# A change to a kernel

A Trainium2 kernel in raw Bass. Each change is traced through the code before it is run; then its result is given, and at the end why.

## The inputs

From the reference program:

~~~python
kernel_name = 'mk_macaron_d1_jaxref_r4_be4fd2'
~~~

The reference program's inputs, by name, type and shape:

~~~text
L0_attn_x: float32 [2, 4096, 256]
L0_attn_Wq: float32 [256, 256]
L0_attn_Wk: float32 [256, 256]
L0_attn_Wv: float32 [256, 256]
L0_attn_Wb: float32 [256, 4]
L0_attn_conv_q_w: float32 [256, 1, 4]
L0_attn_conv_k_w: float32 [256, 1, 4]
L0_attn_conv_v_w: float32 [256, 1, 4]
L0_attn_rms_w: float32 [64]
L0_attn_Wo: float32 [256, 256]
L0_ffn_gate_w: float32 [256, 8]
L0_ffn_w1: float32 [8, 256, 128]
L0_ffn_w2: float32 [8, 128, 256]
L0_ffn_w3: float32 [8, 256, 128]
~~~

## The kernel

This version passes the check below. Parts that the changes do not touch are left out, as marked.

~~~python
from contextlib import ExitStack
import concourse.bass as bass
from concourse import mybir
P = 128
B, L, DM = 2, 4096, 256
NT = B * L // P
KC = DM // P
E, HF = 8, 128
TPB = 4
TB = TPB * P
H, D, KW = 4, 64, 4
PR = H // 2
NB = NT // TPB
GB = 8
NG = NT // GB
NTP = NT + E
# ... lines 17 to 30 left out
def wait(eng, sem, value):
    if not (isinstance(value, int) and value <= 0):
# ... lines 33 to 67 left out
def ffn(nc, name, src, rows1, rows2, sums, kept, fresh, first_stage):
    ctx = ExitStack()
    with ctx:
        def sb(n, shape, dt=F32):
            return ctx.enter_context(nc.sbuf_tensor(f"{name}_{n}", shape, dt))
        def sem(n):
            return kept.semaphore(f"{name}_{n}")
# ... lines 75 to 81 left out
        before = sb("before", [P, P])
# ... lines 83 to 133 left out
        rows = sb("rows", [P, 2, NTP])
# ... lines 135 to 159 left out
        both = pt("both", [P, 2, KC, TB])
# ... lines 161 to 184 left out
        NORM, PICK, ROWS = 4, 13, 6
# ... lines 186 to 193 left out
        def table_row(k, which, engine, most):
            _, got = nc.values_load_multi_w_load_instructions(
                tab[0:1, which, TPB * k:TPB * (k + 1)], engines=[engine], min_val=0, max_val=most,
                skip_runtime_bounds_check_because="the table holds sums of at most seven ones, and rows of the lists")
            return got
        @block.sync
        def _(sp):
# ... lines 201 to 237 left out
            for r in range(2):
                _, ends = nc.values_load_multi_w_load_instructions(
                    fill[0:1, r * E:(r + 1) * E], engines=[mybir.EngineType.SP], min_val=0,
                    max_val=NROWS - 2 * P,
                    skip_runtime_bounds_check_because="a list's end lies in its own part of the rows")
# ... lines 243 to 260 left out
        def _(pe):
# ... lines 262 to 287 left out
            def positions(m):
                pe.wait_ge(mask_ready, m + 1)
                pe.wait_ge(colsum_ready, 1)
                wait(pe, row_part, ROWS * m)
# ... lines 292 to 361 left out
            for start, end in HALVES:
# ... lines 363 to 365 left out
                for k in range(start, end):
# ... lines 367 to 371 left out
                    if k + 2 < end:
                        turn_rows(k + 2)
                    of = now
                down(end - 1, of)
        @block.vector
        def _(dve):
# ... lines 378 to 458 left out
            def places(m):
                n = ROWS * m
# ... lines 461 to 474 left out
            def tile_table():
                end = nextrow[:, NG % 2] if first_stage else kept.ends[:]
                if first_stage:
                    dve.wait_ge(row_part, ROWS * NG)
                dve.tensor_copy(fill[:], end.rearrange("p r e -> p (r e)")).then_inc(tab_ready, 1)
                dve.tensor_tensor(count[:], end, first_row[:], ALU.subtract).then_inc(table, 1)
# ... lines 481 to 503 left out
                dve.tensor_reduce(rows[:], skipped, AX.X, ALU.add).then_inc(table, 1)
# ... lines 505 to 508 left out
                dve.tensor_tensor(rows[:], tile_row[:], rows[:], ALU.add).then_inc(table, 1)
                dve.wait_ge(table, 14)
                dve.tensor_tensor(tab[:, 1, :].rearrange("p (r t) -> p r t", r=2), rows[:],
# ... lines 512 to 574 left out
            for start, end in HALVES:
# ... lines 576 to 579 left out
                for k in range(start, end):
# ... lines 581 to 584 left out
                    if k + 2 < end:
# ... lines 586 to 589 left out
                results(end - 1)
        @block.scalar
        def _(act):
# ... lines 593 to 645 left out
            for start, end in HALVES:
# ... lines 647 to 651 left out
                for k in range(start, end):
                    silu(k)
                    high_hidden(k)
                    if k + 2 < end:
                        high_part(k + 2)
                    if k + 3 < end:
# ... lines 658 to 661 left out
        def _(pool):
# ... lines 663 to 669 left out
            def scatter(m):
                pool.wait_ge(row_part, ROWS * (m + 1))
# ... lines 672 to 726 left out
def attention(nc, name, src, dst, rows1, n_dram, i_dram, r_dram, kept, fresh):
    ctx = ExitStack()
    NS = L // P
# ... lines 730 to 733 left out
    with ctx:
        def sb(n, shape, dt=F32):
            return ctx.enter_context(nc.sbuf_tensor(f"{name}_{n}", shape, dt))
        def sem(n):
            return kept.semaphore(f"{name}_{n}")
# ... lines 739 to 803 left out
        before = sb("before", [P, P])
# ... lines 805 to 869 left out
        (gT_done, gT_ready, glg_done, glg_read, gstats_part, gmv_ready, gvar_ready, grstd_ready, gnorm_part, gpick,
         gmask_ready, gexp_ready, gscl_part, gscl_ready, gpos_done, grow_part, grow_made, xg_loaded, gscattered) = (
            sem(n) for n in ("gT_done", "gT_ready", "glg_done", "glg_read", "gstats_part", "gmv_ready", "gvar_ready",
                             "grstd_ready", "gnorm_part", "gpick", "gmask_ready", "gexp_ready", "gscl_part",
                             "gscl_ready", "gpos_done", "grow_part", "grow_made", "xg_loaded", "gscattered"))
        block = ctx.enter_context(nc.Block())
        x_v = src.rearrange("(s n p) d -> n p s d", s=2, p=P)
        x2_v = dst.rearrange("(s n c p) d -> n s p c d", s=2, c=4, p=P)
        o_v = dst.rearrange("(s n p) d -> n p s d", s=2, p=P)
        TERMS = [(0, 0), (0, 1), (1, 0)]
        SOLVE = 2 * SB - 2
        R16 = 16 * 6
        ZEROED = 10
        NORM, PICK, ROWS = 4, 13, 6
        def after(f):
            m, par, turn = f
            return m + 1, (par + 1) % 4, turn + par % 2
        def steps_of(eng, body):
            def go(i, c, f, g, t, s, u, v):
                body(*(((4 * i + c + d), (c + d) % 4, 2 * i + (c + d) // 2) if on else None
                       for d, on in ((3, f), (2, g), (1, t), (0, s), (-1, u))),
                     ((i - 1 if c > 0 else i - 2), c) if v else None)
            for c in range(1, 4):
                go(-1, c, True, c > 1, c > 2, False, False, False)
            for i in range(2):
                for c in range(4):
                    go(i, c, True, True, True, True, i + c > 0, i > 0 and c > 0)
            with eng.Fori(2, NS // 4 - 1) as i:
                for c in range(4):
                    go(i, c, True, True, True, True, True, True)
# ... lines 900 to 906 stand in the diff
            def hold(sem, value):
                wait(sp, sem, value)
                pass_by(sp, passed)
            def load_residual(st):
                m, par, _ = st
                hold(stored, 16 * (m - 1))
                hold(gT_done, m - 1)
                hold(gmv_ready, m - 1)
                sp.dma_start(xres[:, par % 2], x_v[m]).then_inc(res_loaded, 16)
            def store_result(st):
                m, par, _ = st
                hold(y_read, m + 1)
                sp.dma_start(o_v[m], xres[:, par % 2]).then_inc(stored, 16)
            def load_batch(v):
                n = v[0]
                hold(stored, 64 * (n + 1))
                hold(gscattered, 16 * GB * n)
                for s in range(2):
                    sp.dma_start(xg[:, s:GB:2, 0:DM], x2_v[n, s]).then_inc(xg_loaded, 16)
            def spread_blocks(g):
                m, par, _ = g
                for s in range(2):
                    hold(gram_read[s], PR * (m + 1))
                for b in range(NBK):
                    a = slice(b * SB, (b + 1) * SB)
                    sp.dma_start(n_dram[b].rearrange("g r c -> r g c"),
                                 nn[a, par % 2].rearrange("p s h t -> p (s h) t")[:, :, a]).then_inc(blocks_out, 16)
            def take_blocks(g):
                m = g[0]
# ... lines 936 to 970 left out
            hold(stored, 16 * NS)
            hold(gscattered, 16 * NT)
        @block.tensor
        def _(pe):
# ... lines 975 to 1040 left out
            def first_products16(t):
                m, par, _ = t
                pe.wait_ge(r16_ready, R16 * (m + 1))
                for s in range(2):
                    pe.wait_ge(gram_read[s], min(PR * (m + 2), PR * NS) if isinstance(m, int) else PR * (m + 2))
# ... lines 1046 to 1092 left out
                    for h in range(H):
                        last = pe.matmul(tp[0:64, s, 2 * P + h * 64:2 * P + (h + 1) * 64],
                                         nn[:, par % 2, s, h, 0:64], tu[:, s, h, P // 2:],
                                         start=(h == 0), stop=True, skip_group_check=True)
                    last.then_inc(tx_done[s], 1)
            def second_products64(t):
                m, par, _ = t
                for s in range(2):
                    pe.wait_ge(tx_ready[s], m + 1)
                    pass_by(pe, passed)
                    for h in range(H):
                        last = pe.matmul(tp[0:64, s, h * 64:(h + 1) * 64], tt[0:64, s, h], x64[0:64, s, h],
                                         start=(h == 0), stop=True, skip_group_check=True)
                    last.then_inc(u64_done[s], 1)
            def column_sums():
                pe.wait_ge(g_set, 3)
                pe.wait_ge(g_loaded, 16)
                for q in range(KC):
                    last = pe.matmul(sc[:, 1, 0:E], ones[:], gws[:, q, :], start=(q == 0), stop=(q == KC - 1),
                                     skip_group_check=True)
                last.then_inc(colsum_done, 1)
            def gate_turn(u):
                m, par, _ = u
                pe.wait_ge(y_read, m + 1)
                for s in range(2):
                    pe.wait_ge(s_ready[s], m + 3 if not isinstance(m, int) else min(m + 3, NS + 1))
                pass_by(pe, passed)
                for q in range(KC):
                    for s in range(2):
# ... lines 1122 to 1131 stand in the diff
                                         start=(s == 0 and q == 0), stop=(q == KC - 1), skip_group_check=True)
                last.then_inc(glg_done, 1)
# ... lines 1134 to 1139 stand in the diff
                pe.matmul(sc[:, 1, 2 * E:a], ones[:], upto8[:, :, GB - 1:2 * GB - 1].rearrange("p r j e -> p r (j e)"),
                          start=False, stop=True, skip_group_check=True)
                pe.matmul(sc[:, 1, a:b], ones[:], upto8[:, :, 2 * GB - 1, :],
                          start=False, stop=True, skip_group_check=True).then_inc(gpos_done, 1)
            def state_in(st, v):
                m, par, _ = st
                if isinstance(m, int) and m == 0:
                    pe.wait_ge(colsum_ready, 1)
                for s in range(2):
# ... lines 1149 to 1155 stand in the diff
                                         start=(r == 0), stop=True, skip_group_check=True)
                    last.then_inc(ks_done[s], 1)
            def out_in(st):
                m, par, _ = st
                wait(pe, y_read, m)
                for s in range(2):
                    for r in range(PR):
                        pe.matmul(ob[:, s * DM + r * P:s * DM + (r + 1) * P], kq[:, par, r, s, 1, :],
                                  state[:, s, r, :], start=(s == 0 and r == 0), stop=False, skip_group_check=True)
            def mids(st):
                m, par, _ = st
                for s in range(2):
                    pe.wait_ge(r_ready[s], m + 1)
                    pe.wait_ge(tc_ready[s], m + 1)
                    for h in range(H):
                        r = h // 2
                        last = pe.matmul(sc[:, s, h * P:(h + 1) * P], tc[:, s, h, :], vn[:, par, s, r * P:(r + 1) * P],
                                         start=(h == 0), stop=True, skip_group_check=True)
                    last.then_inc(mid_done[s], 1)
            def state_out(st):
                m, par, _ = st
                for s in range(2):
                    pe.wait_ge(mid_ready[s], m + 1)
                    mm = mid[:, s].rearrange("p h (g d) -> p (h g) d", d=D)
                    for r in range(PR):
                        last = pe.matmul(sc[:, s, r * P:(r + 1) * P], ktok[:, par, s, r * P:(r + 1) * P],
                                         mm[:, 4 * r:4 * r + 4:3, :], start=(r == 0), stop=True,
                                         skip_group_check=True)
                    last.then_inc(ds_done[s], 1)
# ... lines 1185 to 1212 left out
            def body(f, g, t, s, u, v):
                if s:
                    state_in(s, v)
                if g:
                    if isinstance(g[0], int) and g[0] == 0:
# ... lines 1218 to 1230 left out
                    first_products16(t)
                if f:
                    qkv(f, 0)
                    beta_rows(f)
                if t:
                    second_products16(t)
                if f:
                    qkv(f, 1)
                if t:
                    first_products32(t)
                if s:
                    out_turn(s)
                if f:
                    qkv(f, 2)
                if t:
                    second_products32(t)
                if f:
                    beta_turn(f)
                if s:
                    state_out(s)
                if t:
                    first_products64(t)
                if s:
                    out_project(s)
                if u:
                    gate_turn(u)
                if f:
                    turn_back(f)
# ... lines 1259 to 1266 stand in the diff
            steps_of(pe, body)
        @block.vector
        def _(dve):
            def norm_stats(f):
                m, par, turn = f
                dve.wait_ge(x_loaded[par % 2], 16 * (turn + 1))
                wait(dve, xn_ready, m)
                pass_by(dve, passed)
                for s in range(2):
                    dve.bn_stats(stats[:, s, :], xin[:, par % 2, s, :]).then_inc(stats_part, 1)
                dve.wait_ge(stats_part, 2 * (m + 1))
                pass_by(dve, passed)
                for s in range(2):
                    last = dve.bn_aggr(mv[:, s, :], stats[:, s, :])
                last.then_inc(stats_ready, 1)
            def norm_in(f):
                m, par, turn = f
                dve.wait_ge(rstd_ready, m + 1)
                wait(dve, xT_done, m)
                for s in range(2):
                    last = dve.tensor_scalar(xn[:, s, :], xin[:, par % 2, s, :], mv[:, s, 0:1], rstd[:, s:s + 1],
                                             ALU.subtract, ALU.mult)
                last.then_inc(xn_ready, 1)
            def x_low(f):
                m = f[0]
                dve.wait_ge(xhi_ready, m + 1)
                dve.tensor_tensor(xlo[:].rearrange("p c t -> p (c t)"), fr[:, 0, :],
                                  xhi[:].rearrange("p c t -> p (c t)").bitcast(F32), ALU.subtract).then_inc(xlo_ready, 1)
# ... lines 1295 to 1317 left out
            def norms(f):
                m, par, _ = f
                dve.wait_ge(sq_ready, m + 1)
                wait(dve, og_ready, m - 3)
                wait(dve, cc_ready, m)
                dve.tensor_reduce(ss[:, par].rearrange("p s j h -> p (s j h)"),
                                  sq.rearrange("p s j (h d) -> p (s j h) d", d=D), AX.X, ALU.add).then_inc(ss_ready, 1)
                dve.wait_ge(ss_ready, m + 1)
                dve.reciprocal(rk[:], ss[:, par, :, 0, :]).then_inc(rk_ready, 1)
                dve.wait_ge(rk_ready, m + 1)
                dve.wait_ge(beta_ready, m + 1)
                dve.tensor_tensor(cc[:, par], beta[:], rk[:], ALU.mult).then_inc(cc_ready, 1)
# ... lines 1330 to 1412 left out
                wait(dve, oT_done, m)
                dve.tensor_tensor(on[:].rearrange("p s (h d) -> p (s h) d", d=D),
                                  ob[:].rearrange("p (g d) -> p g d", d=D),
                                  og[:].rearrange("p s h -> p (s h)").unsqueeze(2).broadcast_to([P, 2 * H, D]),
                                  ALU.mult).then_inc(on_ready, 1)
            def out_low(st):
                m = st[0]
                dve.wait_ge(othi_ready, m + 1)
                dve.tensor_tensor(otlo[:].rearrange("p r s t -> p (r s t)"), ob[:],
                                  othi[:].rearrange("p r s t -> p (r s t)").bitcast(F32), ALU.subtract)\
                   .then_inc(otlo_ready, 1)
            def residual(st):
                m, par, _ = st
                dve.wait_ge(y_done, m + 1)
                dve.wait_ge(res_loaded, 16 * (m + 1))
                x = xres[:, par % 2].rearrange("p s d -> p (s d)")
                dve.tensor_tensor(x, ob[:], x, ALU.add).then_inc(y_read, 1)
            def gate_stats(u):
                m, par, _ = u
                dve.wait_ge(y_read, m + 1)
                pass_by(dve, passed)
                for s in range(2):
                    dve.bn_stats(gstats[:, s, :], xres[:, par % 2, s, :]).then_inc(gstats_part, 1)
                dve.wait_ge(gstats_part, 2 * (m + 1))
                pass_by(dve, passed)
                for s in range(2):
                    last = dve.bn_aggr(gmv[:, par, s, :], gstats[:, s, :])
                last.then_inc(gmv_ready, 1)
# ... lines 1441 to 1447 stand in the diff
            def over(t):
                return t.unsqueeze(2).broadcast_to([P, GB, E])
            def of_tiles(t):
                return t.unsqueeze(1).broadcast_to([P, GB, E])
            def gate_norm(v):
                n = v[0]
                if isinstance(n, int) and n == 0:
                    dve.wait_ge(g_set, 6)
                    dve.wait_ge(colsum_ready, 1)
                    dve.wait_ge(zeroed, 1 + ZEROED)
                dve.wait_ge(grstd_ready, n + 1)
                pass_by(dve, passed)
                dve.tensor_tensor(gshift[:].rearrange("p (c s) -> p c s", s=2), gmv[:, :, :, 0],
                                  grstd[:].rearrange("p (c s) -> p c s", s=2), ALU.mult).then_inc(gnorm_part, 1)
                dve.wait_ge(glg_read, 4 * (n + 1))
                dve.tensor_tensor(gscaled[:], glg[:], over(grstd[:]), ALU.mult).then_inc(gnorm_part, 1)
                dve.wait_ge(gnorm_part, NORM * n + 1)
                dve.tensor_tensor(gcorr[:], over(gshift[:]), of_tiles(colsum[:]), ALU.mult).then_inc(gnorm_part, 1)
                dve.wait_ge(gnorm_part, NORM * n + 3)
                dve.tensor_tensor(gnormed[:], gscaled[:], gcorr[:], ALU.subtract).then_inc(gnorm_part, 1)
            def gate_first(v):
                n = v[0]
                k = PICK * n
                dve.wait_ge(gnorm_part, NORM * (n + 1))
                dve.tensor_reduce(lmax[:], gnormed[:], AX.X, ALU.max).then_inc(gpick, 1)
                dve.wait_ge(gpick, k + 1)
                wait(dve, gexp_ready, n)
                dve.tensor_tensor(lsub[:, :, 0:E], gnormed[:], over(lmax[:]), ALU.subtract).then_inc(gpick, 1)
                dve.wait_ge(gpick, k + 2)
                dve.scalar_tensor_tensor(first[:], lsub[:, :, 0:E], 0.0, of_tiles(rank[:]), ALU.is_ge, ALU.mult)\
                   .then_inc(gpick, 1)
                dve.wait_ge(gpick, k + 3)
                dve.tensor_reduce(rank1[:], first[:], AX.X, ALU.max).then_inc(gpick, 1)
                dve.wait_ge(gpick, k + 4)
                wait(dve, gpos_done, n)
                dve.tensor_tensor(choice[:, 0], first[:], over(rank1[:]), ALU.is_equal).then_inc(gpick, 1)
# ... lines 1484 to 1499 left out
            def gate_sums(v):
                n = v[0]
                k = PICK * n
                dve.wait_ge(gpick, k + 11)
                dve.tensor_tensor(upto2[:, :, GB:], choice, picked[:, :, GB - 1:2 * GB - 1], ALU.add).then_inc(gpick, 1)
                dve.wait_ge(gpick, k + 12)
                dve.tensor_tensor(upto4[:, :, GB:], upto2[:, :, GB:], upto2[:, :, GB - 2:2 * GB - 2], ALU.add)\
                   .then_inc(gpick, 1)
                dve.wait_ge(gpick, k + 13)
                dve.tensor_tensor(upto8[:, :, GB:], upto4[:, :, GB:], upto4[:, :, GB - 4:2 * GB - 4], ALU.add)\
                   .then_inc(gmask_ready, 1)
            def gate_scores(v):
                n = v[0]
                dve.wait_ge(gexp_ready, n + 1)
                dve.tensor_reduce(lsum[:], lexp[:, :, 0:E], AX.X, ALU.add).then_inc(gscl_part, 1)
                dve.wait_ge(gscl_part, 2 * n + 1)
                dve.reciprocal(scl[:, 0], lsum[:]).then_inc(gscl_part, 1)
                dve.wait_ge(gscl_part, 2 * n + 2)
                dve.tensor_tensor(scl[:, 1], lexp[:, :, E], scl[:, 0], ALU.mult).then_inc(gscl_ready, 1)
            def gate_row_ends(v):
                n = v[0]
                factors, addends = (xg[:, :, DM + 1 + k:DM + 5:2] for k in range(2))
                scores = scl[:].rearrange("p r j -> p j r")
                wait(dve, gscattered, 16 * GB * n)
                pass_by(dve, passed)
                dve.tensor_scalar(xg[:, :, DM], xg[:, :, DM], 4.0 * P, None, ALU.add).then_inc(grow_made, 1)
                dve.wait_ge(gscl_ready, n + 1)
                dve.tensor_tensor(factors, scores, grstd[:].unsqueeze(2).broadcast_to([P, GB, 2]), ALU.mult)\
# ... lines 1528 to 1534 stand in the diff
                wait(dve, grow_part, ROWS * n)
                dve.tensor_tensor(row[:], sc[:, 1, 2 * E:a].rearrange("p (r j e) -> p r j e", r=2, e=E),
                                  kept.ends[:].unsqueeze(2).broadcast_to([P, 2, GB, E]), ALU.add).then_inc(grow_part, 1)
# ... lines 1538 to 1543 stand in the diff
                dve.tensor_reduce(slot[:], chosen[:], AX.X, ALU.add).then_inc(grow_part, 1)
                dve.wait_ge(grow_part, ROWS * n + 4)
                wait(dve, gscattered, 16 * GB * n)
                dve.tensor_copy(slots[:], slot[:, 0]).then_inc(grow_part, 1)
                dve.tensor_copy(xg[:, :, DM + 5], slot[:, 1]).then_inc(grow_part, 1)
            def column_sums_out():
                dve.wait_ge(colsum_done, 1)
                dve.tensor_copy(colsum[:], sc[:, 1, 0:E]).then_inc(colsum_ready, 1)
            def clear_buffers():
                for s in range(2):
                    dve.memset(state[:, s], 0.0).then_inc(s_ready[s], 1)
                for buf in (mid, r16b, i16, i32, tu, r32b):
                    dve.memset(buf[:], 0.0).then_inc(zeroed, 1)
                for buf in (picked, upto2, upto4, upto8):
                    dve.memset(buf[:, :, 0:GB], 0.0).then_inc(zeroed, 1)
            norm_stats((0, 0, 0))
            norm_in((0, 0, 0))
            dve.memset(raw[:], 0.0).then_inc(zeroed, 1)
            dve.wait_ge(zeroed, 1)
            def body(f, g, t, s, u, v):
                more = f and not (isinstance(f[0], int) and f[0] + 1 >= NS)
                if g:
                    if isinstance(g[0], int) and g[0] == 0:
                        dve.wait_ge(masks, 1)
                    gram_out(g, 0)
                if f:
                    history(f)
                if s:
                    remainder(s)
                if g:
# ... lines 1574 to 1586 stand in the diff
                    first_out16(t)
                if more:
                    norm_stats(after(f))
                if t:
                    second_out16(t)
                if s:
                    out_scale(s)
                if f:
                    conv(f, 0, 1)
                    conv(f, 0, 2, 3)
                if t:
                    first_out32(t)
                if f:
                    conv(f, 1, 1, 2)
                if t:
                    second_out32(t)
                if s:
                    out_low(s)
                if f:
                    conv(f, 1, 3)
                if s:
                    state_add(s)
                if f:
                    if isinstance(f[0], int) and f[0] == 0:
                        clear_buffers()
                    betas(f)
                    conv(f, 2, 1, 2)
                    conv(f, 2, 3)
                if s:
                    residual(s)
# ... lines 1617 to 1635 stand in the diff
            steps_of(dve, body)
        @block.scalar
        def _(act):
            def load_x(f):
                m, par, _ = f
                wait(act, xn_ready, m - 1)
                pass_by(act, passed)
                act.dma_start(xin[:, par % 2], x_v[m]).then_inc(x_loaded[par % 2], 16)
            def x_high(f):
                m = f[0]
                act.wait_ge(xT_done, m + 1)
                wait(act, qkv_done, 3 * m)
                act.activation(xhi[:].rearrange("p c t -> p (c t)"), fr[:, 0, :], ACT.Copy).then_inc(xhi_ready, 1)
            def raw_out(f, j):
                m = f[0]
                act.wait_ge(qkv_done, 3 * m + j + 1)
                act.wait_ge(hist_ready, m + 1)
                act.activation(raw[:, j].rearrange("p r s t -> p (r s) t")[:, :, KW - 1:],
                               fr[:, (2, 0, 1)[j], :].rearrange("p (g t) -> p g t", t=P), ACT.Copy).then_inc(raw_ready, 1)
            def tap0(f, j):
                m = f[0]
                act.wait_ge(raw_ready, 3 * m + j + 1)
                wait(act, silu_ready, 3 * m)
                wait(act, kx_ready, 2 * m)
                wait(act, ss_ready, m)
                for r in range(PR):
                    act.activation(acc[:, j, r], raw[:, j, r, :, 0:P], ACT.Copy, scale=taps[:, j, r, 0:1])\
                       .then_inc(tap0_ready, 1)
            def beta_tanh(f):
# ... lines 1665 to 1763 left out
            def body(f, g, t, s, u, v):
                more = f and not (isinstance(f[0], int) and f[0] + 1 >= NS)
# ... lines 1766 to 1772 left out
                    mid_out(s)
                    out_squares(s)
                if f:
                    raw_out(f, 0)
                if t:
                    first_rows(t)
                if f:
                    beta_tanh(f)
                    tap0(f, 0)
                if t:
                    rows32(t)
                if f:
                    raw_out(f, 1)
                if t:
                    inverses32(t)
                if f:
                    tap0(f, 1)
                    raw_out(f, 2)
                    tap0(f, 2)
                if s:
                    out_high(s)
                if t:
                    first_out64(t)
                if f:
                    silus(f, 0)
                    silus(f, 1)
                    silus(f, 2)
                if u:
                    gate_turned(u)
# ... lines 1802 to 1808 stand in the diff
        def _(pool):
            count = [0]
            def link(ins):
                count[0] += 1
                ins.then_inc(mask_step, 1)
                pool.wait_ge(mask_step, count[0])
            def select(view, pattern, base, mult, op=ALU.is_ge, fill=0.0):
                link(pool.affine_select(out=view, in_=view, compare_op=op, fill=fill, base=base, pattern=pattern,
                                        channel_multiplier=mult))
            def inverse_std(m):
                pool.wait_ge(stats_ready, m + 1)
                wait(pool, xn_ready, m)
                pass_by(pool, passed)
                pool.tensor_scalar(var_eps[:], mv[:, :, 1], EPS, None, ALU.add).then_inc(rstd_part, 1)
                pool.wait_ge(rstd_part, m + 1)
                pool.tensor_tensor(rstd[:], var_eps[:], powers[:, 1, 0:2], ALU.pow).then_inc(rstd_ready, 1)
            def gate_pow(v):
                n = v[0]
                pool.wait_ge(gmv_ready, 4 * (n + 1))
                wait(pool, grow_made, 3 * n)
                pass_by(pool, passed)
                pool.tensor_scalar(gvar[:].rearrange("p (c s) -> p c s", s=2), gmv[:, :, :, 1], EPS, None, ALU.add)\
# ... lines 1831 to 1843 stand in the diff
            link(pool.memset(powers[:, 0, :], 0.5))
            link(pool.memset(powers[:, 1, :], -0.5))
            inverse_std(0)
            link(pool.memset(below[:], 1.0))
            select(below[:], [[-1, P]], -1, 1)
            link(pool.memset(upto[:], 1.0))
            select(upto[:], [[1, P]], 0, -1)
            for buf, edge in ((same16, 16), (same32, 32)):
                v = buf[:].rearrange("p (b t) -> p b t", t=edge)
                link(pool.memset(buf[:], 1.0))
                select(v, [[-edge, P // edge], [0, edge]], 0, 1)
                select(v, [[edge, P // edge], [0, edge]], edge - 1, -1)
            link(pool.tensor_copy(odd_even[:, 0:1], same16[:, 0:1]))
            link(pool.tensor_copy(odd_even[:, 1:2], same16[:, SB:SB + 1]))
            for b in range(2, NBK):
                k = b % 2
                link(pool.tensor_tensor(odd_even[:, k:k + 1], odd_even[:, k:k + 1], same16[:, SB * b:SB * b + 1], ALU.add))
            link(pool.memset(eye[:], 0.0))
            link(pool.affine_select(out=eye[:], in_=eye[:], compare_op=ALU.not_equal, fill=1.0, base=0,
                                    pattern=[[-1, SB], [1, SB]], channel_multiplier=0))
            pool.memset(kx[:], 0.0).then_inc(masks, 1)
            pool.wait_ge(masks, 1)
            pool.memset(ones[:], 1.0).then_inc(g_set, 1)
            pool.memset(before[:], 1.0).then_inc(g_set, 1)
            pool.wait_ge(g_set, 2)
            pool.affine_select(out=before[:], in_=before[:], compare_op=ALU.is_ge, fill=0.0, base=-1,
                               pattern=[[1, P]], channel_multiplier=-1).then_inc(g_set, 1)
            pool.iota(rank[:], [[-1, E]], base=E, channel_multiplier=0, allow_small_or_imprecise_dtypes=True)\
                .then_inc(g_set, 1)
# ... lines 1873 to 1882 left out
            def invert_blocks(g, first, end):
# ... lines 1884 to 1889 left out
                for j in range(first, end):
# ... lines 1891 to 1897 left out
                if end < SB - 1:
# ... lines 1899 to 1907 left out
                    wait(pool, mid_done[s], m - 3)
                pool.tensor_tensor(vn[:, par].rearrange("p s (h d) -> p (s h) d", d=D),
                                   vtok[:].rearrange("p (g d) -> p g d", d=D),
                                   kn[:].rearrange("p s h -> p (s h)").unsqueeze(2).broadcast_to([P, 2 * H, D]),
                                   ALU.mult).then_inc(vn_ready, 1)
            def out_factor(st):
                m, par, _ = st
                pool.wait_ge(oms_ready, m + 1)
                wait(pool, og_ready, m)
                pass_by(pool, passed)
                pool.tensor_scalar(ovar[:], oms[:], 1.0 / D, None, ALU.mult).then_inc(ovar_part, 1)
                pool.tensor_scalar(oeps[:], ss[:, par, :, 1, :], D * EPS, None, ALU.mult).then_inc(ovar_part, 1)
                pool.wait_ge(ovar_part, 2 * m + 2)
                pool.tensor_tensor(osum[:], ovar[:], oeps[:], ALU.add).then_inc(osum_ready, 1)
                pool.wait_ge(osum_ready, m + 1)
                wait(pool, on_ready, m)
                pool.tensor_tensor(og[:], osum[:], powers[:, 1, :].rearrange("p (s h) -> p s h", s=2),
                                   ALU.pow).then_inc(og_ready, 1)
            def body(f, g, t, s, u, v):
                more = f and not (isinstance(f[0], int) and f[0] + 1 >= NS)
                if v and v[1] == 1:
                    gate_pow(v)
                if s:
                    out_factor(s)
                if more:
                    inverse_std(f[0] + 1)
                if g:
                    invert_blocks(g, 1, SB // 2 - 2)
                    invert_blocks(g, SB // 2 - 2, SB - 1)
# ... lines 1937 to 1945 stand in the diff
        return nc.dram_tensor(n, shape, F32, kind="Internal").ap()
    x1, x2 = dram("x_after_first", [B * L, DM]), dram("x_after_attention", [B * L, DM])
    rows1, rows2 = dram("first_rows", [NROWS, ROW]), dram("second_rows", [NROWS, WIDE])
    n_dram, i_dram = dram("small_blocks", [8, 8, 16, 16]), dram("small_inverses", [8, 8, 16, 16])
    r_dram = dram("small_inverses_turned", [16, 8, 8, 16])
    fresh = Fresh(wq, wk, wv, wb, cq, ck, cv, rms_w, wo, gate_w, w1, w2, w3)
    flat_x, flat_out = x.rearrange("b l d -> (b l) d"), out.rearrange("b l d -> (b l) d")
    with ExitStack() as ctx:
        kept = Kept(ctx, nc)
        ffn(nc, "ffn1", flat_x, rows1, rows2, x1, kept, fresh, True)
        kept.clear_semaphores()
        attention(nc, "attn", x1, x2, rows1, n_dram, i_dram, r_dram, kept, fresh)
        kept.clear_semaphores()
        ffn(nc, "ffn2", x2, rows1, rows2, flat_out, kept, fresh, False)
_INS = ["L0_attn_x", "L0_attn_Wq", "L0_attn_Wk", "L0_attn_Wv", "L0_attn_Wb", "L0_attn_conv_q_w", "L0_attn_conv_k_w",
        "L0_attn_conv_v_w", "L0_attn_rms_w", "L0_attn_Wo", "L0_ffn_gate_w", "L0_ffn_w1", "L0_ffn_w2", "L0_ffn_w3"]
_OUTS = [((B, L, DM), "float32")]
def kernel(**inputs):
    import numpy as _np
    import concourse.bacc as _bacc
    from concourse import mybir as _mybir
    from concourse.bass_utils import run_bass_kernel_spmd as _run
    nc = _bacc.Bacc("TRN2", target_bir_lowering=False, num_devices=1)
    arrays, args = {}, []
    for name in _INS:
        a = _np.ascontiguousarray(inputs[name])
        arrays[f"in_{name}_dram"] = a
        args.append(nc.dram_tensor(f"in_{name}_dram", a.shape, _mybir.dt.from_np(a.dtype), kind="ExternalInput").ap())
    for i, (shape, dtype) in enumerate(_OUTS):
# ... lines 1975 to 1979 left out
~~~

## The check

Each version is built for the chip and then run in the instruction-level simulator with its race detector on. The run must end, and the outputs must be finite and agree with the reference within bounds. A version can fail by a data race, a semaphore race, a deadlock, NaN or inf, wrong values, a read of memory that it has not written, or a refusal by the build. The simulator fills memory that was never written with NaN and refuses most reads of bytes that still belong to an earlier tile. The race detector takes semaphore waits and drains, with what follows from them, as order. Queue order serves between TensorE's matmuls and transposes, except in the row-tile case below; on another engine it does not order a compute instruction's write after an earlier compute instruction's read, whatever the distance. It also counts as data races, when nothing orders them, two engines on one PSUM bank and 32-partition quadrant, reads included; two matmuls from different row tiles of one tiling mode into one bank and quadrant; and two Pool instructions in which different Q7 cores both read or both write the same 16 partitions, the cores being counted from each operand's start partition. A wait on an engine's compute instruction covers its earlier compute instructions. Most reads of SBUF or PSUM bytes last written under another tensor's name are refused, padding included.

## Change 1, to the kernel above

~~~diff
--- before.py
+++ after.py
@@ -900,7 +900,7 @@
             for c in range(4):
                 go(NS // 4 - 1, c, c < 1, c < 2, c < 3, True, True, True)
             go(NS // 4, 0, False, False, False, False, True, True)
-            for c in range(1, 3):
+            for c in range(1, 4):
                 go(NS // 4, c, False, False, False, False, False, True)
         @block.sync
         def _(sp):
@@ -1122,10 +1122,12 @@
                         last = pe.transpose(sc[:, 0, (2 * q + s) * P:(2 * q + s + 1) * P],
                                             xres[:, par % 2, s, q * P:(q + 1) * P], ident[:])
                 last.then_inc(gT_done, 1)
-            def gate_products(u):
+            def gate_products(u, v):
                 m = u[0]
                 pe.wait_ge(gT_ready, m + 1)
                 wait(pe, glg_read, m)
+                if v and v[1] == 0:
+                    pe.wait_ge(grow_part, ROWS * v[0] + 2)
                 for s in range(2):
                     for q in range(KC):
                         last = pe.matmul(sc[:, 1, s * E:(s + 1) * E], gT[:, q, s * P:(s + 1) * P], gws[:, q, :],
@@ -1134,6 +1136,8 @@
             def positions(v, u):
                 n = v[0]
                 pe.wait_ge(gmask_ready, n + 1)
+                if u is None:
+                    pe.wait_ge(glg_read, NS)
                 a, b = 2 * E + 2 * GB * E, 2 * E + 2 * (GB + 1) * E
                 pe.matmul(sc[:, 1, 2 * E:a], before[:], choice.rearrange("p r j e -> p r (j e)"),
                           start=u is None, stop=False, skip_group_check=True)
@@ -1149,7 +1153,7 @@
                     pe.wait_ge(s_ready[s], m + 1)
                     if s == 1:
                         wait(pe, glg_read, m - 1)
-                        if v and v[1] == 3:
+                        if v and v[1] == 0:
                             pe.wait_ge(grow_part, ROWS * v[0] + 2)
                     for r in range(PR):
                         last = pe.matmul(sc[:, s, r * P:(r + 1) * P], kq[:, par, r, s, 0, :], state[:, s, r, :],
@@ -1259,8 +1263,8 @@
                 if t:
                     second_products64(t)
                 if u:
-                    gate_products(u)
-                if v and v[1] == 2:
+                    gate_products(u, v)
+                if v and v[1] == 3:
                     positions(v, u)
                 if t and isinstance(t[0], int) and t[0] == 0:
                     column_sums()
@@ -1441,7 +1445,7 @@
             def gate_products_out(u, v):
                 m, par, _ = u
                 dve.wait_ge(glg_done, m + 1)
-                if v and v[1] == 2:
+                if v and v[1] == 3:
                     dve.wait_ge(gpos_done, v[0] + 1)
                 dve.tensor_copy(glg[:, 2 * par:2 * par + 2].rearrange("p j e -> p (j e)"), sc[:, 1, 0:2 * E])\
                    .then_inc(glg_read, 1)
@@ -1528,7 +1532,7 @@
                    .then_inc(grow_made, 1)
                 dve.scalar_tensor_tensor(addends, scores, -1.0, gshift[:].unsqueeze(2).broadcast_to([P, GB, 2]),
                                          ALU.mult, ALU.mult).then_inc(grow_made, 1)
-            def gate_places(v):
+            def gate_ends(v):
                 n = v[0]
                 a, b = 2 * E + 2 * GB * E, 2 * E + 2 * (GB + 1) * E
                 dve.wait_ge(gpos_done, n + 1)
@@ -1538,6 +1542,8 @@
                 dve.wait_ge(grow_part, ROWS * n + 1)
                 dve.tensor_tensor(kept.ends[:], kept.ends[:], sc[:, 1, a:b].rearrange("p (r e) -> p r e", r=2), ALU.add)\
                    .then_inc(grow_part, 1)
+            def gate_places(v):
+                n = v[0]
                 dve.wait_ge(grow_part, ROWS * n + 2)
                 dve.tensor_tensor(chosen[:], choice, row[:], ALU.mult).then_inc(grow_part, 1)
                 dve.wait_ge(grow_part, ROWS * n + 3)
@@ -1574,13 +1580,6 @@
                     gram_out(g, 1)
                 if f:
                     x_low(f)
-                if v and v[1] == 1:
-                    gate_norm(v)
-                    gate_first(v)
-                if v and v[1] == 2:
-                    gate_sums(v)
-                if u:
-                    gate_stats(u)
                 if s:
                     out_norm(s)
                 if t:
@@ -1617,19 +1616,27 @@
                 if t:
                     scale_inverse(t)
                 if v and v[1] == 1:
+                    gate_norm(v)
+                    gate_first(v)
+                if v and v[1] == 2:
                     gate_second(v)
+                    gate_sums(v)
+                if v and v[1] == 3:
+                    gate_scores(v)
+                    gate_row_ends(v)
+                if u:
+                    gate_stats(u)
                 if t:
                     second_out64(t)
                 if more:
                     norm_in(after(f))
-                if v and v[1] == 2:
-                    gate_scores(v)
-                    gate_row_ends(v)
-                if f:
-                    norms(f)
                 if u:
                     gate_products_out(u, v)
-                if v and v[1] == 2:
+                if v and v[1] == 3:
+                    gate_ends(v)
+                if f:
+                    norms(f)
+                if v and v[1] == 3:
                     gate_places(v)
                 if t and isinstance(t[0], int) and t[0] == 0:
                     column_sums_out()
@@ -1802,7 +1809,7 @@
                 if f:
                     lone_keys(f)
                     squares(f)
-                if v and v[1] == 1:
+                if v and v[1] == 2:
                     gate_exps(v)
             steps_of(act, body)
         @block.gpsimd
@@ -1831,13 +1838,13 @@
                     .then_inc(gvar_ready, 1)
                 pool.wait_ge(gvar_ready, n + 1)
                 pool.tensor_tensor(grstd[:], gvar[:], powers[:, 1, :], ALU.pow).then_inc(grstd_ready, 1)
-            def gate_scatter(v, rows):
+            def gate_scatter(v, first_tile, end):
                 n = v[0]
                 pool.wait_ge(grow_part, ROWS * (n + 1))
                 pool.wait_ge(grow_made, 3 * (n + 1))
                 pool.wait_ge(xg_loaded, 32 * (n + 1))
                 pass_by(pool, passed)
-                for j in rows:
+                for j in range(first_tile, end):
                     pool.indirect_dma_start(
                         out=rows1, out_offset=bass.IndirectOffsetOnAxis(ap=slots[:, j:j + 1], axis=0),
                         in_=xg[:, j, :], in_offset=None).then_inc(gscattered, 16)
@@ -1937,9 +1944,10 @@
                 if f:
                     key_norms(f)
                     values(f)
-                if v and v[1] != 1:
-                    last = isinstance(v[0], int) and v[0] == NS // 4 - 1
-                    gate_scatter(v, range(GB) if last else {2: range(2), 3: range(2, 5), 0: range(5, GB)}[v[1]])
+                if v and v[1] == 3:
+                    gate_scatter(v, 0, GB if isinstance(v[0], int) and v[0] == NS // 4 - 1 else 3)
+                if v and v[1] == 0:
+                    gate_scatter(v, 3, GB)
             steps_of(pool, body)
 def build(nc, x, wq, wk, wv, wb, cq, ck, cv, rms_w, wo, gate_w, w1, w2, w3, out):
     def dram(n, shape):
~~~

### Trace

1. The hunks in order.
   - `steps_of`: the drain gains turn (8,3), with v=(7,3) only.
   - `gate_products(u, v)`: adds a `grow_part` wait at c=0.
   - `positions`: adds a `glg_read` wait of NS when u is None.
   - `state_in`: its `grow_part` wait moves from c=3 to c=0.
   - PE `body`: `positions` moves from c=2 to c=3 (sc bank 1).
   - `gate_products_out`: its `gpos_done` wait moves to c=3.
   - `gate_places` splits into `gate_ends` (row, kept.ends) and `gate_places` (chosen, slot, slots, xg).
   - DVE `body`: `gate_norm`/`gate_first` move late in c=1, `gate_second`/`gate_sums` go to c=2, scores and row ends to c=3, `gate_stats` behind `residual`, `norms` behind `gate_products_out`.
   - ACT: `gate_exps` moves to c=2.
   - Pool: scatter takes tiles 0..2 at c=3 and 3..7 at c=0, or all eight for batch 7.

2. Turn numbers. NS=32. `go(i, c)` gives s=4i+c, u=4i+c-1, and v=(i-1,c), or (i-2,0) at c=0. v first appears at (1,1)=(0,1), then (0,2) and (0,3), and (0,0) at turn (2,0). The Fori covers i=2..6. Turn (7,0) has (5,0) and (7,1..3) have batch 6. Turn (8,0) has (6,0) with u=31, and (8,1..3) have batch 7 with u None. Each batch meets c=1,2,3,0 once, except batch 7, which lacks c=0.

3. Are all tiles scattered? Batches 0..6 send 3 at c=3 and 5 at c=0. Batch 7 meets `isinstance(v[0], int) and v[0] == NS // 4 - 1` at (8,3) and sends 8. The total is 64 tiles, so `hold(gscattered, 16 * NT)` is met. In the Fori `v[0]` is no int, so 3 are sent; at (7,3) it is 6, so 3 are sent.

4. Bank 1 of sc at turn (i,3). `gate_products` starts with `start=(s == 0 and q == 0)`, clearing the bank's bits. `positions` writes columns 16:144 and 144:160 with start=False, so first writes overwrite and the second matmul adds. The Trainium skill's PSUM page states this rule. At (8,3) `start=u is None` does the clearing, and the a:b columns then overwrite too.

5. Can a read of bank 1 meet a PE write? `gate_products_out` at c=3 waits on `gpos_done` n+1, after the last matmul of `positions`. `gate_ends` reads later on the same engine. The next PE write to bank 1 is `state_in` with s=1 at (i+1,0). There v[0]=i-1 is the same n, and it waits for `ROWS * v[0] + 2`, which row and ends supply. At (8,0) s is None, so `state_in` is absent. The bank's next writer is `gate_products(31, (6,0))`, and its new wait of 6*6+2=38 protects the ends read of (7,3). At (8,3) `positions` waits for `glg_read` 32, from `gate_products_out(31)` at (8,0). No unordered pair remains there.

6. Does `gate_stats` behind `residual` lose an order? It opens with `dve.wait_ge(y_read, m + 1)`. Formerly residual(m) came after gate_stats(m-1) on DVE, so that wait covered the earlier `bn_aggr` read of gstats. Now residual(m) precedes gate_stats(m-1) in the same turn. Another wait must cover `bn_aggr(m-1)` before `bn_stats(m)` writes gstats.
   - With f present, `norms` follows `gate_stats` and waits `ss_ready, m + 1` on its own reduce, which was issued after `bn_aggr`. That covers turns through (7,0).
   - From (7,1) to (7,2), `gate_sums` at (7,2) waits on `gpick` for instructions issued after gate_stats(28), before gate_stats(29).
   - From (7,2) to (7,3), `gate_scores` waits on `gscl_part` 2n+1 before gate_stats(30).
   - From (7,3) to (8,0), `gate_ends` waits on `grow_part` ROWS*n+1 for row, issued after bn_aggr(30). gate_stats(31) follows.

   Every consecutive pair has a covering wait.

7. gmv and xres. At (i,1) gate_stats(4i) writes gmv part 0, which batch i-1 reads. `gate_norm` comes before it and waits on `grstd_ready` n+1, after Pool's read, and on `gnorm_part` NORM*n+1, after the gshift read. `load_residual(m)` holds `gmv_ready` m-1, the stats of m-2 in the turn before s=m, so residual(m) can obtain its data without the current turn's stats. The call site of `load_residual` is left out.

8. glg at (i,1). `gate_products_out(4i)` overwrites entries that gscaled read. `gate_norm` waits on NORM*n+3, past gscaled, before issuing gnormed. That is earlier on the same queue, so the order holds.

9. Gate chain buffers. `gate_first` writes choice[:, 0] after `gpos_done` n, so PE has finished with choice and upto8 of the previous batch. DVE's own read of choice, in chosen(n-1) at the previous c=3, is covered by `gnorm_part` waits on later instructions. `gate_sums` waits `gpick` k+11..k+13 as before. `gate_exps` is largely unseen; at (i,2) it can follow `gate_second` of the same turn, and `gate_scores` at (i,3) waits `gexp_ready` n+1. lsub is guarded by `gexp_ready` n.

10. grstd, gshift, xg and slots. Pool's `gate_pow(n)` waits `grow_made` 3n, after row ends of n-1 at the previous c=3. gshift is rewritten only after the resulting `grstd_ready`. `gate_row_ends` and `gate_places` wait `gscattered` 16*GB*n, completed by Pool at (i,0), three turns earlier. Scatter waits for `grow_part` ROWS*(n+1), so all six increments have fired before slots is read.

11. Could the new order deadlock? At (i,3) DVE needs `gexp_ready` (ACT, end of (i,2)), then `glg_done` and `gpos_done`. PE `positions` needs `gmask_ready` from (i,2); `gate_products` needs `gT_ready`, and ACT's `gate_turned` precedes `lone_keys` and `squares`. `norms` now waits behind `gate_products_out`. PE's preceding steps include `turn_back(f)` and `second_products64`, whose DVE work `second_out64` still precedes. The body of `turn_back` is left out, and nothing printed makes it need `cc_ready` of the same f. Pool reaches scatter after `key_norms(f)`, and DVE's `gate_places` needs only the previous batch's scatters. No printed cycle appears.

12. Names and counts. `gate_places` no longer uses a and b; `gate_ends` defines both. grow_part counts row 1, ends 2, chosen 3, slot 4, slots 5 and xg 6, equal to ROWS. In row, kept.ends is read before ends writes it, and the wait ROWS*n+1 stands between.

13. Did the early gate block cover other DVE reuse? Its `gstats_part` wait sat before `out_norm`. Turns (-1,*) and (0,0) already lack u, and `norm_stats` carries its own `stats_part` wait soon after. The guards of `out_norm` and `first_out16` in the drain are left out.

14. Weighing. The riskiest new arrangement is gstats reuse after `y_read` stops covering `bn_aggr`. It is closed by `norms`' `ss_ready` wait and, in the drain, by the `gpick`, `gscl_part` and `grow_part` waits. The bank 1 hand-over is closed by `pe.wait_ge(grow_part, ROWS * v[0] + 2)` in both `state_in` and `gate_products`. The forecast is a pass, with residual doubt in the unseen bodies.

Verdict before the run: it passes the check (chance of passing: 80 in 100).

### Result

The version passed the check.

## Why change 1 passed

A near version failed with a data race:

~~~text
PsumBankConflict: PSUM bank conflict (core 0): PE WRITE(attn_sc) and the earlier DVE READ(attn_sc) both use PSUM bank 6, partitions 0-31, and nothing orders them: the earlier instruction is DVE instruction #2951 and engine PE is only synchronized with DVE instructions through #2949.
Prior Instruction I-19376 : DVE TensorTensor wait:S[attn_grow_part]>=37 out=[dt.float32@ends_set:[[16, 128], [1, 16]]] in=[dt.float32@ends_set:[[16, 128], [1, 16]], dt.float32@attn_sc_set+656:[[1024, 128], [1, 16]]] op=AluOpType.add  update:S[attn_grow_part]++1
[cut]
~~~

From that version to this one:

~~~diff
--- before.py
+++ after.py
@@ -1123,8 +1123,10 @@
                                             xres[:, par % 2, s, q * P:(q + 1) * P], ident[:])
                 last.then_inc(gT_done, 1)
-            def gate_products(u):
+            def gate_products(u, v):
                 m = u[0]
                 pe.wait_ge(gT_ready, m + 1)
                 wait(pe, glg_read, m)
+                if v and v[1] == 0:
+                    pe.wait_ge(grow_part, ROWS * v[0] + 2)
                 for s in range(2):
                     for q in range(KC):
@@ -1135,4 +1137,6 @@
                 n = v[0]
                 pe.wait_ge(gmask_ready, n + 1)
+                if u is None:
+                    pe.wait_ge(glg_read, NS)
                 a, b = 2 * E + 2 * GB * E, 2 * E + 2 * (GB + 1) * E
                 pe.matmul(sc[:, 1, 2 * E:a], before[:], choice.rearrange("p r j e -> p r (j e)"),
@@ -1260,5 +1264,5 @@
                     second_products64(t)
                 if u:
-                    gate_products(u)
+                    gate_products(u, v)
                 if v and v[1] == 3:
                     positions(v, u)
~~~

The weakest place is the hand-over of `sc[:, 1]` from the `kept.ends` add in `gate_ends` to TensorE. Since the move to c=3, the next PE write comes at c=0. Usually that is `state_in`, which waits for `ROWS * v[0] + 2`. At turn (8,0) `s` is None, so only `gate_products(31)` writes there. Its own wait, 6*6+2=38, covers the batch 6 read.

The near version lacks that wait. Its message names a DVE add waiting for `grow_part` 37 = 6*6+1 and reading `attn_sc_set+656` = 512+144, which is `sc[:, 1, a:b]` in `gate_ends` at turn (7,3). The PE instruction is not printed; it is likely `gate_products(31)`. `wait(pe, glg_read, m)` with m=31 reaches only `gate_products_out(30)`, the copy two instructions before the ends add, which fits #2949 against #2951.

In the kernel before the change this read came at c=2, and `state_in` at c=3 waited for it, at (7,3) too.

The rule is the checker's, seen in the message: two engines on one bank and quadrant need an order. The Trainium skill's PSUM page calls an overlap a hardware error; a chip run was not run.

The trace in hindsight. The forecast was right. Step 5 decided it: it saw that `state_in` is absent at (8,0), found `gate_products(31, (6,0))` as the next writer, and closed it with 6*6+2=38. The near version's message confirms that pair's DVE side. Step 6 also recounts correctly: each gstats reuse has a covering wait. Step 11 rested on the left-out `turn_back` and step 13 on left-out drain guards; steps 7 and 9 noted the unseen `load_residual` call and `gate_exps`. The pass settles those doubts for the simulator.

When a PSUM read moves to another turn of a software pipeline, find the next writer of that bank in every drain turn, where the stage holding the usual guard may be absent, and check that a wait at or before this writer on its engine covers the read.
